# Router logits computed as 32×32 blocks with the gate as the stationary operand, then block-transposed on the vector engine

A Trainium2 kernel in raw Bass, reviewed for correctness before it was run.

## The reference

~~~python
import numpy as np
import jax
import jax.numpy as jnp
def _softmax(x, axis=-1):
    return jax.nn.softmax(x, axis=axis)
def _gelu(x):
    return jax.nn.gelu(x, approximate=True)
def _silu(x):
    return jax.nn.silu(x)
def _sigmoid(x):
    return jax.nn.sigmoid(x)
def _layernorm(x, axis=-1, eps=1e-05):
    m = jnp.mean(x, axis=axis, keepdims=True)
    v = jnp.var(x, axis=axis, keepdims=True)
    return (x - m) / jnp.sqrt(v + eps)
def _scatter_add(tgt, idx, src, axis=0):
    return tgt.at[idx].add(src)
def _segment_sum(src, seg, n):
    return jax.ops.segment_sum(src, seg, n)
kernel_name = 'mk_perceiver_d1_seqx_r4_9c2898'
def setup_inputs(seed: int=0):
    np.random.seed(seed)
    _w = jnp.asarray
    def _rec_inputs():
        import jax
        import jax.numpy as jnp
        _rk = jax.random.key(seed)
        x = -0.000125 + 0.9999 * jax.random.normal(jax.random.fold_in(_rk, 1), (16, 64, 1024), jnp.float32)
        _lenS = 64 - jax.random.randint(jax.random.fold_in(_rk, 7), (16,), 0, max(1, 64 // 4) + 1, jnp.int32)
        _lenS2 = 1024 - jax.random.randint(jax.random.fold_in(_rk, 8), (16,), 0, max(1, 1024 // 4) + 1, jnp.int32)
        _ctx_4096P = jax.random.normal(jax.random.fold_in(_rk, 11), (16, 16, 1024), jnp.float32)
        _ctx_4096c = jax.random.dirichlet(jax.random.fold_in(_rk, 511), 0.3 * jnp.ones((16,), jnp.float32), (16, 1024))
        _ctx_4096t = jnp.einsum('bsk,bkd->bsd', _ctx_4096c, _ctx_4096P)
        _ctx_4096t = _ctx_4096t * jax.lax.rsqrt(jnp.mean(jnp.square(_ctx_4096t)) + 1e-12) * 0.953939
        ctx_4096 = -5.72187e-05 + 0.999849 * (_ctx_4096t + 0.3 * jax.random.normal(jax.random.fold_in(_rk, 611), (16, 1024, 1024), jnp.float32))
        return (x, ctx_4096)
    x, ctx_4096 = _rec_inputs()
    def _L0_xattn_setup():
        import jax, jax.numpy as jnp
        import numpy as np
        QMIN = 0.0
        QMAX = 255.0
        def fake_quant(x, scale, zp):
            s = scale.reshape(())
            z = zp.reshape(())
            q = jnp.clip(jnp.round(x / s + z), QMIN, QMAX)
            return (q - z) * s
        key = jax.random.key(seed)
        k1, k2 = jax.random.split(key)
        B, M, K, N = (4, 512, 1024, 1024)
        x1 = jax.random.normal(k1, (B, M, K), dtype=jnp.float32)
        x2 = jax.random.normal(k2, (B, K, N), dtype=jnp.float32)
        x1_scale = jnp.full((1,), 8.0 / 255.0, dtype=jnp.float32)
        x1_zp = jnp.full((1,), 128.0, dtype=jnp.float32)
        x2_scale = jnp.full((1,), 8.0 / 255.0, dtype=jnp.float32)
        x2_zp = jnp.full((1,), 128.0, dtype=jnp.float32)
        return {'x1': x1, 'x2': x2, 'x1_scale': x1_scale, 'x1_zp': x1_zp, 'x2_scale': x2_scale, 'x2_zp': x2_zp}
    _L0_xattn_all = _L0_xattn_setup()
    _L0_xattn_in = {k: v for k, v in _L0_xattn_all.items() if k in ('x1_scale', 'x1_zp', 'x2_scale', 'x2_zp')}
    del _L0_xattn_all
    def _L0_attn_setup():
        import math
        import jax, jax.numpy as jnp
        import numpy as np
        NUM_HEADS = 32
        HIDDEN = 1024
        HEAD_DIM = HIDDEN // NUM_HEADS
        NEG_INF = -1e+30
        def _alibi_slopes(n: int) -> jnp.ndarray:
            cp2 = 2 ** math.floor(math.log2(n))
            base = 2.0 ** (-2.0 ** (-(math.log2(cp2) - 3)))
            slopes = base ** np.arange(1, cp2 + 1, dtype=np.float64)
            if cp2 != n:
                extra_base = 2.0 ** (-2.0 ** (-(math.log2(2 * cp2) - 3)))
                rem = min(cp2, n - cp2)
                extra = extra_base ** np.arange(1, 1 + 2 * rem, 2, dtype=np.float64)
                slopes = np.concatenate([slopes, extra])
            return jnp.asarray(slopes, dtype=jnp.float32)
        key = jax.random.key(seed)
        k1, k2, k3 = jax.random.split(key, 3)
        B, S = (2, 512)
        hidden_states = jax.random.normal(k1, (B, S, HIDDEN), dtype=jnp.float32)
        Wqkv = jax.random.normal(k2, (HIDDEN, NUM_HEADS * HEAD_DIM + 2 * HEAD_DIM), dtype=jnp.float32) * 0.02
        Wo = jax.random.normal(k3, (HIDDEN, HIDDEN), dtype=jnp.float32) * 0.02
        return {'hidden_states': hidden_states, 'Wqkv': Wqkv, 'Wo': Wo}
    _L0_attn_all = _L0_attn_setup()
    _L0_attn_in = {k: v for k, v in _L0_attn_all.items() if k in ('Wqkv', 'Wo')}
    del _L0_attn_all
    def _L0_ffn_setup():
        import jax, jax.numpy as jnp
        import numpy as np
        @jax.custom_vjp
        def ste_sign(w):
            return jnp.sign(w)
        def _ste_fwd(w):
            return (jnp.sign(w), w)
        def _ste_bwd(w, g):
            mask = ((w > -1) & (w < 1)).astype(g.dtype)
            return (g * mask,)
        ste_sign.defvjp(_ste_fwd, _ste_bwd)
        key = jax.random.key(seed)
        k = jax.random.split(key, 6)
        B, S, H, O, E = (4, 512, 1024, 1024, 8)
        return {'x': jax.random.normal(k[0], (B, S, H), dtype=jnp.float32), 'weight': jax.random.normal(k[1], (O, H), dtype=jnp.float32) * 0.02, 'bias': jax.random.normal(k[2], (O,), dtype=jnp.float32) * 0.02, 'gate_w': jax.random.normal(k[3], (E, H), dtype=jnp.float32) * 0.02, 'in_channel_scale': jax.random.normal(k[4], (E, H), dtype=jnp.float32), 'out_channel_scale': jax.random.normal(k[5], (E, O), dtype=jnp.float32)}
    _L0_ffn_all = _L0_ffn_setup()
    _L0_ffn_in = {k: v for k, v in _L0_ffn_all.items() if k in ('weight', 'bias', 'gate_w', 'in_channel_scale', 'out_channel_scale')}
    del _L0_ffn_all
    return {'x': x, 'ctx_4096': ctx_4096, 'L0_xattn_x1_scale': _L0_xattn_in['x1_scale'], 'L0_xattn_x1_zp': _L0_xattn_in['x1_zp'], 'L0_xattn_x2_scale': _L0_xattn_in['x2_scale'], 'L0_xattn_x2_zp': _L0_xattn_in['x2_zp'], 'L0_attn_Wqkv': _L0_attn_in['Wqkv'], 'L0_attn_Wo': _L0_attn_in['Wo'], 'L0_ffn_weight': _L0_ffn_in['weight'], 'L0_ffn_bias': _L0_ffn_in['bias'], 'L0_ffn_gate_w': _L0_ffn_in['gate_w'], 'L0_ffn_in_channel_scale': _L0_ffn_in['in_channel_scale'], 'L0_ffn_out_channel_scale': _L0_ffn_in['out_channel_scale']}
def reference(x, ctx_4096, L0_xattn_x1_scale, L0_xattn_x1_zp, L0_xattn_x2_scale, L0_xattn_x2_zp, L0_attn_Wqkv, L0_attn_Wo, L0_ffn_weight, L0_ffn_bias, L0_ffn_gate_w, L0_ffn_in_channel_scale, L0_ffn_out_channel_scale):
    import jax
    import jax.numpy as jnp
    def _L0_xattn_ref(x1, x2, x1_scale, x1_zp, x2_scale, x2_zp):
        import jax, jax.numpy as jnp
        import numpy as np
        QMIN = 0.0
        QMAX = 255.0
        def fake_quant(x, scale, zp):
            s = scale.reshape(())
            z = zp.reshape(())
            q = jnp.clip(jnp.round(x / s + z), QMIN, QMAX)
            return (q - z) * s
        q1 = fake_quant(x1, x1_scale, x1_zp)
        q2 = fake_quant(x2, x2_scale, x2_zp)
        return jnp.matmul(q1, q2)
    def _L0_attn_ref(hidden_states, Wqkv, Wo):
        import math
        import jax, jax.numpy as jnp
        import numpy as np
        NUM_HEADS = 32
        HIDDEN = 1024
        HEAD_DIM = HIDDEN // NUM_HEADS
        NEG_INF = -1e+30
        def _alibi_slopes(n: int) -> jnp.ndarray:
            cp2 = 2 ** math.floor(math.log2(n))
            base = 2.0 ** (-2.0 ** (-(math.log2(cp2) - 3)))
            slopes = base ** np.arange(1, cp2 + 1, dtype=np.float64)
            if cp2 != n:
                extra_base = 2.0 ** (-2.0 ** (-(math.log2(2 * cp2) - 3)))
                rem = min(cp2, n - cp2)
                extra = extra_base ** np.arange(1, 1 + 2 * rem, 2, dtype=np.float64)
                slopes = np.concatenate([slopes, extra])
            return jnp.asarray(slopes, dtype=jnp.float32)
        B, S, H = hidden_states.shape
        nH, d = (NUM_HEADS, HEAD_DIM)
        scale = d ** (-0.5)
        qkv = hidden_states @ Wqkv
        q = qkv[..., :nH * d].reshape(B, S, nH, d)
        k = qkv[..., nH * d:nH * d + d]
        v = qkv[..., nH * d + d:]
        scores = jnp.einsum('bqhd,bkd->bhqk', q, k) * scale
        pos_q = jnp.arange(S)[:, None]
        pos_k = jnp.arange(S)[None, :]
        slopes = _alibi_slopes(nH)
        alibi = slopes[:, None, None] * (pos_k - pos_q).astype(jnp.float32)
        causal = pos_k <= pos_q
        scores = jnp.where(causal[None, None], scores + alibi[None], NEG_INF)
        probs = jax.nn.softmax(scores, axis=-1)
        attn = jnp.einsum('bhqk,bkd->bqhd', probs, v).reshape(B, S, H)
        return attn @ Wo
    def _L0_ffn_ref(x, weight, bias, gate_w, in_channel_scale, out_channel_scale):
        import jax, jax.numpy as jnp
        import numpy as np
        @jax.custom_vjp
        def ste_sign(w):
            return jnp.sign(w)
        def _ste_fwd(w):
            return (jnp.sign(w), w)
        def _ste_bwd(w, g):
            mask = ((w > -1) & (w < 1)).astype(g.dtype)
            return (g * mask,)
        ste_sign.defvjp(_ste_fwd, _ste_bwd)
        B, S, H = x.shape
        xf = x.reshape(-1, H)
        router_logits = xf @ gate_w.T
        routing = jax.nn.softmax(router_logits.astype(jnp.float32), axis=1).astype(x.dtype)
        in_scale = routing @ in_channel_scale
        out_scale = routing @ out_channel_scale
        wb = ste_sign(weight)
        out = xf * in_scale @ wb.T * out_scale + bias
        return out.reshape(B, S, -1)
    x = x + _L0_xattn_ref(_layernorm(x, axis=-1), ctx_4096, L0_xattn_x1_scale, L0_xattn_x1_zp, L0_xattn_x2_scale, L0_xattn_x2_zp)
    x = x + _L0_attn_ref(_layernorm(x, axis=-1), L0_attn_Wqkv, L0_attn_Wo)
    x = x + _L0_ffn_ref(_layernorm(x, axis=-1), L0_ffn_weight, L0_ffn_bias, L0_ffn_gate_w, L0_ffn_in_channel_scale, L0_ffn_out_channel_scale)
    return x
_drawn_inputs = setup_inputs
def setup_inputs(seed=0):
    import zlib
    import numpy as np
    out = dict(_drawn_inputs(seed))
    spreads = {}
    factors = {'L0_attn_Wqkv': 8.0, 'L0_attn_Wo': 8.0, 'L0_ffn_bias': 64.0}
    for name, (base, spread) in spreads.items():
        noise = np.random.default_rng([zlib.crc32(name.encode()), seed]).standard_normal(out[name].shape)
        drawn = base * np.exp(spread * noise) if base else spread * noise
        out[name] = jnp.asarray(drawn.astype(out[name].dtype))
    for name, factor in factors.items():
        out[name] = (out[name] * factor).astype(out[name].dtype)
    return out
~~~

## The kernel before

This version passed the check below.

Parts that the change does not touch are left out, as marked.

~~~python
from contextlib import ExitStack
import numpy as np
import concourse.bass as bass
from concourse import mybir
F32 = mybir.dt.float32
F16 = mybir.dt.float16
BF16 = mybir.dt.bfloat16
U8 = mybir.dt.uint8
FP8 = mybir.dt.float8e4
I16 = mybir.dt.int16
I32 = mybir.dt.int32
ALU = mybir.AluOpType
ACT = mybir.ActivationFunctionType
AX = mybir.AxisListType
P = 128
B, S, H = 16, 64, 1024
TILES = B * S // P
NH, D = 32, 32
NQKV = NH * D + 2 * D
KT = H // P
E = 8
HALF = 512
EPS = 1e-5
NEG_INF = -1e30
SCALE = float(D) ** -0.5
C_W, C_LN, C_ATT, C_XS = 256.0, 1024.0, 16.0, 16.0
ITEMS = 8
RING = 4
BRING = 6
XBUFS = 4
BASE = 1024.0
BASE_PAIR = float(np.array([0x64006400], np.uint32).view(np.float32)[0])
def alibi_table():
    base = 2.0 ** (-2.0 ** (-(np.log2(NH) - 3)))
    slopes = (base ** np.arange(1, NH + 1, dtype=np.float64)).astype(np.float32)
    pos = np.arange(S, dtype=np.float32)
    d = pos[None, :] - pos[:, None]
    t = slopes.reshape(2, 2, 2, 2, 2).transpose(2, 0, 3, 1, 4).reshape(2, 1, NH // 2, 1) * d[None, :, None, :]
    t = np.where(d[None, :, None, :] <= 0, t, np.float32(NEG_INF))
    return np.ascontiguousarray(t.reshape(P, NH // 2 * S).astype(np.float32))
class Step:
    def __init__(self, i):
        self.i = i
        self.next = i + 1 < TILES
    def is_step(self, *steps):
        return self.i in steps
    def use(self, name):
        return TURNS[name, self.i - (name not in ("T10", "T11", "Tk")) + 2 * (name == "T0")]
    def bank(self, name):
        return self.use(name) % 2
    def turn(self, name):
        return self.use(name) // 2
def turns():
    def of(t, names):
        return [(n, t) for n in names.split()]
    uses = of(0, "T0") + of(1, "T0") + of(0, "T10 T11 Tk PT00 PT01") + of(1, "T10 T11")
    uses += of(0, "O0") + of(1, "Tk") + of(0, "PT10 PT11 O1")
    uses += of(1, "PT00 PT01 O0 PT10 PT11 O1")
    uses += of(0, "T20 T21 rl rT is0 is1")
    for i in range(2, TILES + 1):
        if i > 2:
            uses += of(i - 1, "PT00 PT01 O0 PT10 PT11 O1")
        uses += of(i, "T10 T11 Tk") if i < TILES else []
        uses += of(i - 1, "T20 T21 rl rT is0 is1")
    return {use: n for n, use in enumerate(uses)}
TURNS = turns()
class Chain:
    def __init__(self, e, sem):
        self.e, self.sem, self.n = e, sem, 0
    def link(self, ins):
        ins.then_inc(self.sem, 1)
        self.n += 1
        self.e.wait_ge(self.sem, self.n)
def run_steps(entry, step_0, step_1, opening, burst, tail):
    entry()
    step_0(Step(0))
    step_1(Step(1), Step(2))
    burst(Step(2))
    for i in range(3, TILES):
        opening(Step(i))
        burst(Step(i))
    tail(Step(TILES), Step(TILES + 1))
def at_least(e, sem, value):
    if value > 0:
        e.wait_ge(sem, value)
def build(nc, x, context, wqkv, wo, w_t, bias, quant_in, small_in, scales_in, alibi, out):
    ctx = ExitStack()
    with ctx:
        def sb(name, shape, dt):
            return ctx.enter_context(nc.sbuf_tensor(name, shape, dt))
        def sem(name):
            return ctx.enter_context(nc.semaphore(name))
        Wqkv = [sb(f"Wqkv_{p}", [P, KT, NQKV], F16) for p in ("hi", "lo")]
        Wo_hl = sb("Wo", [P, 2, KT, H], F16)
        Wo = [Wo_hl[:, p] for p in range(2)]
        sgn = sb("sgn", [P, KT, H], FP8)
        under_wo = Wo_hl[:, :, :, :].rearrange("p a k n -> p (a k n)").bitcast(F32)
        under_sgn = sgn[:, :, :].rearrange("p k n -> p (k n)").bitcast(F32)
        wqkv_raw = [under_wo[:, k * NQKV:(k + 1) * NQKV] for k in range(KT - 1)] + [under_sgn[:, 0:NQKV]]
        alibi_sb = sb("alibi_sb", [P, NH // 2 * S], F32)
        bias_sb = sb("bias_sb", [P, H], F32)
        small_sb = sb("small_sb", [P, 4 + KT * E], F32)
        gate_sb = small_sb[:, 4:].rearrange("p (k e) -> p k e", e=E)
        sign_sb, lower_sb, pair_sb = small_sb[0:4 * E, 0:1], small_sb[0:4 * E, 1:2], small_sb[:, 2:4]
        scales = sb("scales", [4 * E, 2, H], F16)
        insc, outsc = scales[:, 0, :], scales[:, 1, :]
        ident = sb("ident", [P, P], F32)
        ident_h = sb("ident_h", [P, P], F16)
        zfrac = sb("zfrac", [P, 3, S], BF16)
        zflag = sb("zflag", [P, 1], I32)
        consts = sb("consts", [P, 2], F32)
        quant = sb("quant", [P, 4], F32)
        (qS1, qZ1, qS2, qZ2) = (quant[:, k:k + 1] for k in range(4))
        qpar = sb("qpar", [P, 10], F32)
        (qR1, qR2, qZi, qF, qZ2s, qS12, qC, qKf, qT1, qT2) = (qpar[:, k:k + 1] for k in range(10))
        zi32 = sb("zi32", [P, 1], I32)
        ring = sb("ring", [P, RING, 2 * H], F32)
        b16 = sb("b16", [P, BRING, 2, H], F16)
        b8 = b16[:, :, :, :].rearrange("p c k n -> p c (k n)").bitcast(U8)\
            .rearrange("p c (n two) -> p c n two", two=2)[:, :, :, 0]
        bfill = b16[:, :, :, :].rearrange("p c k n -> p (c k n)").bitcast(F32)
        X = [sb(f"X{k}", [P, H], F32) for k in range(XBUFS)]
        XL = sb("XL", [P, H], F32)
        a16 = sb("a16", [P, H], F16)
        aq = a16[:, :].bitcast(I16)
        aT = sb("aT", [P, KT, P], F16)
        T16 = [sb(f"T16_{p}", [P, KT, P], F16) for p in ("hi", "lo")]
        XS = [sb(f"XS_{p}", [P, KT, P], F16) for p in ("hi", "lo")]
        ln2T = sb("ln2T", [P, KT, P], F32)
        attT = [sb(f"attT_{p}", [P, KT, P], F16) for p in ("hi", "lo")]
        k_sb = sb("k_sb", [P, P], F32)
        qT = [sb(f"qT_{p}", [P, 2, KT, S], F16) for p in ("hi", "lo")]
        kbd = [sb(f"kbd_{p}", [P, 2, 2 * S], F16) for p in ("hi", "lo")]
        vbd = [[sb(f"vbd{k}_{p}", [P, 2, 2 * D], F16) for p in ("hi", "lo")] for k in range(2)]
        Pr = sb("Pr", [P, 2, NH // 2 * S], F32)
        PT = [sb(f"PT_{p}", [P, 2, HALF], F16) for p in ("hi", "lo")]
        tok = sb("tok", [P, H], F32)
        st = [sb(f"st{k}", [P, 2, 6], F32) for k in range(3)]
        small = sb("small", [P, 21], F32)
        mv = [small[:, 2 * k:2 * k + 2] for k in range(3)]
        rstd = [small[:, 6 + 2 * k:8 + 2 * k] for k in range(3)]
        rowsum = small[:, 15:17]
        rs = small[:, 17:21]
        mx = sb("mx", [P, 2, 16], F32)
        rt = sb("rt", [P, 4 * E], F32)
        rstack = sb("rstack", [P, 4, E], F16)
        rT = sb("rT", [4 * E, P], F16)
        C = ctx.enter_context(nc.psum_tensor("C", [P, 2, HALF], F32))
        T = ctx.enter_context(nc.psum_tensor("T", [P, 2, HALF], F32))
        R = ctx.enter_context(nc.psum_tensor("R", [P, 4, HALF], F32))
        s_quant = sem("s_quant")
        s_const = sem("s_const")
        s_alibi = sem("s_alibi")
        s_bias = sem("s_bias")
        s_warm = sem("s_warm")
        s_ld = [sem(f"s_ld{k}") for k in range(RING)]
        s_rf = [sem(f"s_rf{k}") for k in range(RING)]
        s_lw = [sem(f"s_lw{k}") for k in range(KT)]
        s_x = [sem(f"s_x{k}") for k in range(2)]
        s_scales = sem("s_scales")
        s_out = sem("s_out")
        s_init = sem("s_init")
        s_prep = sem("s_prep")
        s_whi = sem("s_whi")
        s_wlo = sem("s_wlo")
        s_fill = sem("s_fill")
        s_ctx = sem("s_ctx")
        s_st = [sem(f"s_st{k}") for k in range(3)]
        s_rstd = [sem(f"s_rstd{k}") for k in range(3)]
        s_a = sem("s_a")
        s_row = sem("s_row")
        s_xc = sem("s_xc")
        s_T0 = sem("s_T0")
        s_aT = sem("s_aT")
        s_x1 = sem("s_x1sum")
        s_xl1 = sem("s_xl1")
        s_T1 = sem("s_T1")
        s_t1hi = sem("s_t1hi")
        s_kv = sem("s_kv")
        s_qT = sem("s_qT")
        s_k = sem("s_k")
        s_vhi = sem("s_vhi")
        s_v = sem("s_v")
        s_Tk = sem("s_Tk")
# ... lines 185 to 203 left out
        s_rl = sem("s_rl")
        s_nmx = sem("s_nmx")
        s_rexp = sem("s_rexp")
        s_rst = sem("s_rst")
        s_rT = sem("s_rT")
# ... lines 209 to 217 left out
        s_end = sem("s_end")
        s_free = [sem(f"s_free{k}") for k in range(2)]
        s_dve = sem("s_dve")
        s_step = sem("s_step")
# ... lines 222 to 259 left out
        last_sums = (R[:, 2, :], C[:, 0, 0:HALF // 2], C[:, 1, 0:HALF // 2])
        last_cols = (slice(0, HALF), slice(HALF, 3 * HALF // 2), slice(3 * HALF // 2, H))
        last_rows = (slice(0, 2), slice(2, 4), slice(4, KT))
        def last_scales(c):
            return R[:, 3, :] if c == 2 else T[:, Step(TILES).bank(f"is{c}"), 0:HALF // 2]
        block = ctx.enter_context(nc.Block())
        @block.sync
        def _(e):
# ... lines 268 to 282 left out
            def loads(t):
# ... lines 284 to 291 left out
                if t == 0:
                    for k in range(2):
                        e.dma_start(scales_raw[k], scales_in[:, k, :]).then_inc(s_scales, 16)
                    e.dma_start(small_sb[:, :], small_in).then_inc(s_const, 16)
                load_context(t, 6, 2)
                if t > 3:
# ... lines 298 to 305 left out
            for k in range(KT // 2):
                load_piece(k, weight_uses("ffn"), weight_piece(k), wt_v[:, 2 * k:2 * k + 2, :])
            e.dma_start(bias_sb[:, :], bias.rearrange("(o n) -> o n", o=1).broadcast_to([P, H]))\
                .then_inc(s_bias, 16)
            for t in range(2, TILES):
# ... lines 311 to 313 left out
            e.wait_ge(s_y, (TILES - 1) * 2)
            store(TILES - 2, slice(0, H))
            for n in range(2):
                e.wait_ge(s_y, (TILES - 1) * 2 + n + 1)
# ... lines 318 to 323 left out
        def _(e):
            chain = Chain(e, s_pool)
            link = chain.link
            e.memset(rs[:, 3:4], 0.0).then_inc(s_warm, 1)
            e.memset(bfill[:, BRING * H // 2:], BASE_PAIR).then_inc(s_fill, 1)
            for m in (ident, ident_h):
# ... lines 330 to 354 left out
            def total(t, n):
                cols, x_t = slice(n * HALF, (n + 1) * HALF), X[t % XBUFS]
                e.wait_ge(s_fe, t * 2 + n + 1)
                if n == 0:
# ... lines 359 to 434 left out
        def _(e):
# ... lines 436 to 443 left out
            def conv(t, c):
# ... lines 445 to 448 left out
                e.activation(b8[:, c % BRING, :], ring[:, slot, :], ACT.Identity, scale=qR2,
                             bias=qZ2).then_inc(s_rf[slot], 1)
            def wqkv_hi(first, count):
                for k in range(first, first + count):
# ... lines 453 to 464 left out
            def exp(t, h, b):
                e.wait_ge(s_sub[b], t * 2 + h + 1)
                e.activation(heads(h, b), heads(h, b), ACT.Exp).then_inc(s_exp, 1)
            def outscale_copy(s):
                t = s.i - 2
# ... lines 470 to 503 left out
                             scale=dq).then_inc(s_k, 1)
            def v_copy(s):
                e.wait_ge(s_kv, s.i + 1)
                at_least(e, s_pv, (s.i - 1) * 4)
                hi, _ = vbd[s.i % 2]
                for b in range(2):
                    for h in range(2):
                        last = e.activation(hi[h * S:(h + 1) * S, b, h * D:(h + 1) * D],
                                            C[b * S:(b + 1) * S, 0, D:2 * D], ACT.Identity, scale=dq)
                last.then_inc(s_vhi, 1)
            def t2_copy(s, c):
                m = s.i - 1
                e.wait_ge(s_T2, m * 2 + c + 1)
                hi_part(ln2T[:, 4 * c:4 * c + 4, :].rearrange("p k t -> p (k t)"),
                        T[:, s.bank(f"T2{c}"), :], 1.0, s_free[s.bank(f"T2{c}")])
            def q_hi(s, c):
                e.wait_ge(s_qT, s.i * 2 + c + 1)
                at_least(e, s_sc, s.i * 2)
                hi_part(qT[0][:, :, 4 * c:4 * c + 4, :].rearrange("p b g t -> p b (g t)"),
                        query_to(s.i, c).rearrange("p (b q) -> p b q", b=2), dq, s_qhi)
            def k_hi(s):
                e.wait_ge(s_Tk, s.i + 1)
                if s.is_step(0):
                    e.wait_ge(s_const, 16)
                at_least(e, s_sc, s.i * 2)
                for j in range(2):
                    last = e.activation(kbd[0][:, :, j * S:(j + 1) * S],
                                        T[:, s.bank("Tk"), 0:P].rearrange("p (b k) -> p b k", b=2),
                                        ACT.Identity, scale=pair_sb[:, j:j + 1])
                last.then_inc(s_khi, 1)
            def t0_copy(s):
                bank = s.bank("T0")
                e.wait_ge(s_T0, s.i + 2)
                at_least(e, s_ctx, s.i * 4 + 4)
                e.activation(aT[:, :, :].rearrange("p k t -> p (k t)"), T[:, bank, :].bitcast(F16),
                             ACT.Identity).then_inc(s_free[bank], 1)
            def router_exp(s):
                m = s.i - 1
                e.wait_ge(s_nmx, m + 1)
                e.activation(rt[:, E:2 * E], rt[:, 0:E], ACT.Exp, bias=rs[:, 0:1]).then_inc(s_rexp, 1)
            def rt_copy(s):
                m = s.i - 1
                e.wait_ge(s_rT, m + 1)
                at_least(e, s_os, m)
                hi_part(rT[:, :], T[0:4 * E, s.bank("rT"), :].bitcast(F16)[:, 0:P], 1.0,
                        s_free[s.bank("rT")])
            def xs_hi(s, c):
                m = s.i - 1
                e.wait_ge(s_xs, m * 2 + c + 1)
                if c == 0:
                    at_least(e, s_ffn, m * 2)
                hi_part(XS[0][:, 4 * c:4 * c + 4, :], ln2T[:, 4 * c:4 * c + 4, :], 1.0, s_xshi)
            e.dma_start(X[0][:, :], x_v[0]).then_inc(s_x[0], 16)
            e.wait_ge(s_warm, 1)
            e.wait_ge(s_fill, 2)
            e.activation(rs[:, 2:3], rs[:, 3:4], ACT.Identity)
            e.wait_ge(s_prep, 1)
            def entry():
                conv(0, 0)
                conv(0, 1)
                conv(0, 2)
                t0_copy(Step(-1))
                conv(0, 3)
                conv(0, 4)
                conv(0, 5)
            def step_0(s):
                conv(0, 6)
                conv(0, 7)
                wqkv_hi(0, 2)
                t0_copy(s)
                wqkv_hi(2, 2)
                t1_hi(s, 0)
                t1_hi(s, 1)
                wqkv_hi(4, 4)
                for c in range(4):
                    conv(1, c)
                k_copy(s)
                q_hi(s, 0)
                k_hi(s)
# ... lines 583 to 697 left out
            def tail(s, last):
# ... lines 699 to 713 left out
                for c, rows in enumerate(last_rows):
                    e.wait_ge(s_xs, t * 2 + c + 1)
                    hi_part(XS[0][:, rows, :], ln2T[:, rows, :], 1.0, s_xshi)
                outscale_copy(last)
            run_steps(entry, step_0, step_1, opening, burst, tail)
        @block.vector
        def _(e):
# ... lines 721 to 734 left out
            link(e.reciprocal(qR1, qS1))
            link(e.tensor_scalar(zi32[:, :], qZ1, 0.0, 255.0, ALU.max, ALU.min))
            link(e.tensor_copy(qZi, zi32[:, :]))
            link(e.tensor_tensor(qF, qZi, qZ1, ALU.subtract))
# ... lines 739 to 786 left out
            def norm0_quant(t):
                link(e.tensor_scalar(aq, aq, 0.0, 255.0, ALU.max, ALU.min))
                at_least(e, s_xc, t)
                e.tensor_scalar(a16[:, :], aq, qZi, None, ALU.subtract, ALU.add,
# ... lines 791 to 810 left out
            def t1_lo(s, c):
                bank = s.bank(f"T1{c}")
                e.wait_ge(s_t1hi, s.i * 2 + c + 1)
                sl = slice(4 * c, 4 * c + 4)
                lo_part(T16[1][:, sl, :].rearrange("p k t -> p (k t)"), T[:, bank, :],
                        T16[0][:, sl, :].rearrange("p k t -> p (k t)"), C_LN, s_free[bank])
            def v_lo(s):
                e.wait_ge(s_vhi, s.i + 1)
                hi, lo = vbd[s.i % 2]
                for b in range(2):
                    for h in range(2):
                        at = (slice(h * S, (h + 1) * S), b, slice(h * D, (h + 1) * D))
                        last = e.scalar_tensor_tensor(lo[at], C[b * S:(b + 1) * S, 0, D:2 * D],
                                                      1.0 / (C_W * C_LN), hi[at],
                                                      ALU.mult, ALU.subtract)
                last.then_inc(s_v, 1)
# ... lines 827 to 830 left out
            def k_lo(s):
                bank = s.bank("Tk")
                e.wait_ge(s_khi, s.i + 1)
                for j in range(2):
                    at = (slice(None), slice(None), slice(j * S, (j + 1) * S))
                    last = e.scalar_tensor_tensor(kbd[1][at], T[:, bank, 0:P]
                                                  .rearrange("p (b k) -> p b k", b=2),
                                                  pair_sb[:, j:j + 1], kbd[0][at],
                                                  ALU.mult, ALU.subtract)
                last.then_inc(s_free[bank], 1)
            def scores_in(t, h, b):
                e.wait_ge(s_sc, t * 2 + h + 1)
# ... lines 843 to 849 left out
            def row_max(t, h, b):
                e.wait_ge(s_stt, piece(t, h, b) + 1)
                e.tensor_reduce(of_heads(h, b), by_head(h, b), AX.X, ALU.max).then_inc(s_mx, 1)
            def row_sum(t, h, b):
                e.wait_ge(s_exp, piece(t, h, b) + 1)
                link(e.tensor_reduce(of_heads(h, b), by_head(h, b), AX.X, ALU.add))
                e.reciprocal(of_heads(h, b), of_heads(h, b)).then_inc(s_rcp, 1)
            def pt_lo(s, h, b):
                bank = s.bank(f"PT{h}{b}")
                e.wait_ge(s_pthi, piece(s.i - 1, h, b) + 1)
                lo_part(PT[1][:, b, :], T[:, bank, :], PT[0][:, b, :], 1.0, s_free[bank])
            def o_lo(s, h):
                bank = s.bank(f"O{h}")
                e.wait_ge(s_ohi, (s.i - 1) * 2 + h + 1)
                for b in range(2):
                    last = e.scalar_tensor_tensor(
                        attT_half(1, h)[:, b, :, :],
                        T[:, bank, b * 256:(b + 1) * 256].rearrange("p (g t) -> p g t", t=S),
                        C_ATT, attT_half(0, h)[:, b, :, :], ALU.mult, ALU.subtract)
                last.then_inc(s_free[bank], 1)
            def x2(s, n):
                m = s.i - 1
                x_m = X[m % XBUFS]
                e.wait_ge(s_wo, m * 2 + n + 1)
                cols = slice(n * HALF, (n + 1) * HALF)
                e.scalar_tensor_tensor(x_m[:, cols], project_to(m, n), 1.0 / (C_W * C_ATT), x_m[:, cols],
                                       ALU.mult, ALU.add).then_inc(s_x2, 1)
                e.wait_ge(s_x2, m * 2 + n + 1)
                if n == 0:
                    half_stats(2, x_m, 0)
                else:
                    stats(2, x_m, (1,))
            def last_norm2(m):
                e.wait_ge(s_T1, TILES * 2)
                e.wait_ge(s_rstd[2], m + 1)
                for n in range(2):
                    cols = slice(n * HALF, (n + 1) * HALF)
                    e.tensor_scalar(tok[:, cols], X[m % XBUFS][:, cols], mv[2][:, 0:1],
                                    rstd[2][:, 1:2], ALU.subtract, ALU.mult).then_inc(s_xl2, 1)
            def norm2(s):
                m = s.i - 1
                at_least(e, s_y, (s.i - 1) * 2)
                norm(2, m, XL, X[m % XBUFS], lambda ins: ins.then_inc(s_xl2, 1))
            def router_max(s):
                m, bank = s.i - 1, s.bank("rl")
                e.wait_ge(s_rl, m + 1)
                e.tensor_copy(rt[:, 0:E], T[:, bank, 0:E]).then_inc(s_free[bank], 1)
                e.wait_ge(s_free[bank], s.turn("rl") + 1)
                e.tensor_reduce(rs[:, 0:1], rt[:, 0:E], AX.X, ALU.max, negate=True).then_inc(s_nmx, 1)
            def router_probs(s):
                m = s.i - 1
                e.wait_ge(s_rexp, m + 1)
                link(e.tensor_reduce(rs[:, 1:2], rt[:, E:2 * E], AX.X, ALU.add))
                link(e.reciprocal(rs[:, 2:3], rs[:, 1:2]))
                link(e.tensor_scalar(rt[:, 2 * E:3 * E], rt[:, E:2 * E], rs[:, 2:3], None, ALU.mult))
                at_least(e, s_rT, m)
                r2 = rt[:, 2 * E:3 * E].unsqueeze(1).broadcast_to([P, 2, E])
                link(e.tensor_copy(rstack[:, 0:2, :], r2))
                e.tensor_tensor(rstack[:, 2:4, :], r2, rstack[:, 0:2, :], ALU.subtract)\
                    .then_inc(s_rst, 1)
            def xs(s, c):
                m, bank, sl = s.i - 1, s.bank(f"is{c}"), slice(4 * c, 4 * c + 4)
                e.wait_ge(s_is, m * 2 + c + 1)
                rows = ln2T[:, sl, :].rearrange("p k t -> p (k t)")
                e.scalar_tensor_tensor(rows, T[:, bank, :], C_XS, rows, ALU.mult, ALU.mult)\
                    .then_inc(s_xs, 1)
            def xs_lo(s, c):
                m, bank, sl = s.i - 1, s.bank(f"is{c}"), slice(4 * c, 4 * c + 4)
                e.wait_ge(s_xshi, m * 2 + c + 1)
                lo_part(XS[1][:, sl, :], ln2T[:, sl, :], XS[0][:, sl, :], 1.0, s_free[bank])
            def result(s, n):
                t = s.i - 2
                cols = slice(n * HALF, (n + 1) * HALF)
                e.wait_ge(s_ose, t + 1)
                e.wait_ge(s_ffn, t * 2 + n + 1)
                e.scalar_tensor_tensor(XL[:, cols], ffn_to(t, n), 1.0 / C_XS, XL[:, cols],
                                       ALU.mult, ALU.mult).then_inc(s_fe, 1)
            def last_xs(c):
                e.wait_ge(s_is, (TILES - 1) * 2 + c + 1)
                rows = ln2T[:, last_rows[c], :].rearrange("p k t -> p (k t)")
                e.scalar_tensor_tensor(rows, last_scales(c), C_XS, rows, ALU.mult, ALU.mult)                    .then_inc(s_xs, 1)
            def last_xs_lo(c):
                e.wait_ge(s_xshi, (TILES - 1) * 2 + c + 1)
                rows = last_rows[c]
                lo_part(XS[1][:, rows, :], ln2T[:, rows, :], XS[0][:, rows, :], 1.0, s_xslo)
            def last_result(n):
                cols = last_cols[n]
                e.wait_ge(s_ose, TILES)
# ... lines 938 to 1100 left out
        def _(e):
# ... lines 1102 to 1108 left out
            def bank_for(s, name):
                bank = s.bank(name)
                at_least(e, s_free[bank], s.turn(name))
                return bank
            def emptied(s, name):
                e.wait_ge(s_free[s.bank(name)], s.turn(name) + 1)
            def split_product(dst, lhs, rhs, first, last):
                e.matmul(dst, lhs[0], rhs[0], start=first, stop=False)
                e.matmul(dst, lhs[0], rhs[1], start=False, stop=False)
                return e.matmul(dst, lhs[1], rhs[0], start=False, stop=last)
            def t0(s):
                bank = bank_for(s, "T0")
                e.wait_ge(s_a, s.i + 2)
                for k in range(KT):
                    at = slice(k * P, (k + 1) * P)
                    last = e.transpose(T[:, bank, :].bitcast(F16)[:, at], a16[:, at], ident_h[:, :])
                last.then_inc(s_T0, 1)
            def context(t, pair):
# ... lines 1127 to 1173 left out
            def query(s, n, ks=range(KT)):
# ... lines 1175 to 1180 left out
                for k in ks:
                    rows = [t[:, k, :].rearrange("p (b t) -> p b t", b=2) for t in T16]
                    for g in range(4):
                        dst = query_to(s.i, n).rearrange("p (b g t) -> p g b t", b=2, t=S)[:, g]
                        at = (4 * n + g) * P
                        hi, lo = (w[:, k, at:at + P] for w in Wqkv)
                        e.matmul(dst, hi, rows[0], start=k == 0 and g == 0, stop=False,
                                 skip_group_check=True)
                        e.matmul(dst, hi, rows[1], start=False, stop=False, skip_group_check=True)
                        last = e.matmul(dst, lo, rows[0], start=False, stop=k == KT - 1,
                                        skip_group_check=True)
                if ks[-1] == KT - 1:
                    last.then_inc(s_qT, 1)
# ... lines 1194 to 1196 left out
            def scores(s, h):
# ... lines 1198 to 1204 left out
                for b in range(2):
                    for n in range(2):
                        groups = slice(4 * h + 2 * n, 4 * h + 2 * n + 2)
                        cols = slice((2 * b + n) * P, (2 * b + n + 1) * P)
                        for x, y in ((0, 0), (0, 1), (1, 0)):
                            for r in range(2):
                                rows = slice(64 * r, 64 * r + 64)
                                lhs = qT[x][rows, b, groups, :].rearrange("p g t -> p (g t)")
                                last = e.matmul(scores_to(s.i, h)[:, r, cols], lhs, kbd[y][rows, b, :],
# ... lines 1214 to 1225 left out
                            last = e.matmul(T[64 * r:64 * r + 64, bank, b * 256:(b + 1) * 256],
                                            vbd[m % 2][x][:, b, :], PT[y][:, b, r * 256:(r + 1) * 256],
                                            start=x + y == 0, stop=x == 1)
                    last.then_inc(s_pv, 1)
            def project(s, n, ks):
                m = s.i - 1
                if k_low(ks):
                    emptied(s, "O0")
                    if m == 0:
                        e.wait_ge(s_qlo, 3 + n)
                    elif m == 1:
                        e.wait_ge(s_stt, piece(1, 0, 1) + 1)
                    else:
                        e.wait_ge(s_ose, m)
                else:
                    emptied(s, "O1")
                for k in ks:
                    if m == 0 and n == 0:
                        e.wait_ge(s_rf[k // 2], weight_uses("wo") + 1)
                    last = split_product(project_to(m, n), [t[:, k, :] for t in attT],
                                         [w[:, k, n * HALF:(n + 1) * HALF] for w in Wo],
                                         k == 0, k == KT - 1)
                if k == KT - 1:
                    last.then_inc(s_wo, 1)
            def t2(s):
                m = s.i - 1
                rows = tok if m == TILES - 1 else XL
                e.wait_ge(s_xl2, m + 1)
                for c in range(2):
                    if c == 1 and m == TILES - 1:
                        e.wait_ge(s_xl2, m + 2)
                    transposes(s, f"T2{c}", [rows[:, k * P:(k + 1) * P] for k in range(4 * c, 4 * c + 4)],
                               s_T2)
            def router(s):
                bank = bank_for(s, "rl")
                emptied(s, "T20")
                for k in range(KT):
                    if k == KT // 2:
                        emptied(s, "T21")
                    last = e.matmul(T[:, bank, 0:E], ln2T[:, k, :], gate_sb[:, k, :],
                                    start=k == 0, stop=k == KT - 1)
                last.then_inc(s_rl, 1)
            def router_t(s):
                bank = bank_for(s, "rT")
                e.wait_ge(s_rst, s.i)
                e.transpose(T[0:4 * E, bank, :].bitcast(F16)[:, 0:P],
                            rstack[:, :, :].rearrange("p a e -> p (a e)"), ident_h[:, :])\
                    .then_inc(s_rT, 1)
            def inscale(s, c):
                bank = bank_for(s, f"is{c}")
                if c == 0:
                    emptied(s, "rT")
                    if s.is_step(1):
                        e.wait_ge(s_prep, 3)
                for k in range(4):
                    at = (4 * c + k) * P
                    last = e.matmul(T[:, bank, k * P:(k + 1) * P], insc[:, at:at + P], rT[:, :],
                                    start=True, stop=True)
                last.then_inc(s_is, 1)
            def outscale(s, n):
                if s.i <= TILES:
                    emptied(Step(s.i - 1), f"is{n}")
                if s.is_step(2):
                    e.wait_ge(s_x2, 3 + n)
                elif s.i <= TILES:
                    e.wait_ge(s_stt, piece(s.i - 1, 1, 1) + 1)
                elif n == 0:
                    e.wait_ge(s_x2, TILES * 2)
                ins = e.matmul(R[:, n, :], rT[:, :], outsc[:, n * HALF:(n + 1) * HALF],
                               start=True, stop=True)
                if n == 1:
                    ins.then_inc(s_os, 1)
            def ffn(s, n, ks):
                if s.is_step(2) and n == 0 and k_low(ks):
                    e.wait_ge(s_stt, piece(1, 1, 1) + 1)
                if n == 0 and s.i <= TILES:
                    emptied(Step(s.i - 1), "is0" if ks[0] < KT // 2 else "is1")
                if s.i == TILES and n == 0:
                    e.wait_ge(s_v, TILES)
                for k in ks:
# ... lines 1306 to 1311 left out
            def last_inscale(s, c):
# ... lines 1313 to 1317 left out
                for k in range(rows.start, rows.stop):
                    at = (k - rows.start) * P
                    last = e.matmul(last_scales(c)[:, at:at + P], insc[:, k * P:(k + 1) * P],
                                    rT[:, :], start=True, stop=True)
                last.then_inc(s_is, 1)
            def last_ffn(n, chunks):
# ... lines 1324 to 1444 left out
                else:
                    ffn(Step(TILES), 0, low[:2])
                scores(s, 1)
            def tail(s, last):
                ffn(s, 0, low[2:])
                pt(s, 0, 0)
                ffn(s, 0, high[:1])
                pt(s, 0, 1)
                ffn(s, 0, high[1:])
                outscale(s, 0)
                outscale(s, 1)
                ffn(s, 1, low[:1])
                pv(s, 0)
                ffn(s, 1, low[1:])
                project(s, 0, low)
                pt(s, 1, 0)
                pt(s, 1, 1)
                project(s, 1, low)
                pv(s, 1)
                ffn(s, 1, high[:2])
                project(s, 0, high)
                project(s, 1, high)
                ffn(s, 1, high[2:3])
                t2(s)
                router(s)
                ffn(s, 1, high[3:])
                router_t(s)
                for c in range(3):
                    last_inscale(s, c)
                outscale(last, 0)
                outscale(last, 1)
                for n in range(3):
                    last_ffn(n, [0])
                for n in range(3):
                    last_ffn(n, [1, 2])
            run_steps(entry, step_0, step_1, opening, burst, tail)
_INS = ["x", "ctx_4096", "L0_attn_Wqkv", "L0_attn_Wo", "L0_ffn_weight", "L0_ffn_bias"]
_SCALARS = ["L0_xattn_x1_scale", "L0_xattn_x1_zp", "L0_xattn_x2_scale", "L0_xattn_x2_zp"]
def small_table(gate_w):
    t = np.zeros((P, 4 + KT * E), np.float32)
    rows = np.arange(P)
    lower = rows[:4 * E] // E % 2
    t[:4 * E, 0] = 1 - 2 * lower
    t[:4 * E, 1] = lower
    t[:, 2] = rows // D % 2 == 0
    t[:, 3] = rows // D % 2 == 1
    t[:, 4:] = gate_w.T.reshape(KT, P, E).transpose(1, 0, 2).reshape(P, KT * E)
    return t
def kernel(**inputs):
    import concourse.bacc as bacc
    from concourse.bass_utils import run_bass_kernel_spmd
    arrays = {n: np.asarray(inputs[n]) for n in _INS}
    arrays["L0_ffn_weight"] = arrays["L0_ffn_weight"].T
    quant = np.concatenate([np.asarray(inputs[n]).reshape(1) for n in _SCALARS])
    arrays["quant_in"] = np.tile(quant[None, :], (P, 1))
    arrays["small_in"] = small_table(np.asarray(inputs["L0_ffn_gate_w"]))
    scales = [np.asarray(inputs[n]) for n in ("L0_ffn_in_channel_scale", "L0_ffn_out_channel_scale")]
    arrays["scales_in"] = np.tile(np.stack(scales, axis=1), (4, 1, 1))
    arrays["alibi"] = alibi_table()
    arrays = {n: np.ascontiguousarray(a) for n, a in arrays.items()}
    nc = bacc.Bacc("TRN2", target_bir_lowering=False, num_devices=1)
    args = [nc.dram_tensor(n, a.shape, mybir.dt.from_np(a.dtype), kind="ExternalInput").ap()
            for n, a in arrays.items()]
    out = nc.dram_tensor("out", (B, S, H), F32, kind="ExternalOutput").ap()
    build(nc, *args, out)
    r = run_bass_kernel_spmd(nc, [arrays], core_ids=[0])
    return r.results[0]["out"]
~~~

## The change

The router matmul used each 128-token slab of `ln2T` as the stationary operand and streamed only eight gate columns past it. The change swaps the operands. The gate is zero-padded to 32 columns and held stationary, and the tokens stream in four blocks of 32, each block writing its own 32-partition strip of the PSUM bank. One vector-engine 32×32 block transpose then replaces the plain copy out of PSUM and restores the token-per-partition layout in a new tile `rl`, which the max and the exp read.

~~~diff
--- before.py
+++ after.py
@@ -24,8 +24,9 @@
 NEG_INF = -1e30
 SCALE = float(D) ** -0.5
 C_W, C_LN, C_ATT, C_XS = 256.0, 1024.0, 16.0, 16.0
 ITEMS = 8
+BLOCK = 32
 RING = 4
 BRING = 6
 XBUFS = 4
 BASE = 1024.0
@@ -98,10 +99,10 @@
         under_sgn = sgn[:, :, :].rearrange("p k n -> p (k n)").bitcast(F32)
         wqkv_raw = [under_wo[:, k * NQKV:(k + 1) * NQKV] for k in range(KT - 1)] + [under_sgn[:, 0:NQKV]]
         alibi_sb = sb("alibi_sb", [P, NH // 2 * S], F32)
         bias_sb = sb("bias_sb", [P, H], F32)
-        small_sb = sb("small_sb", [P, 4 + KT * E], F32)
-        gate_sb = small_sb[:, 4:].rearrange("p (k e) -> p k e", e=E)
+        small_sb = sb("small_sb", [P, 4 + KT * BLOCK], F32)
+        gate_sb = small_sb[:, 4:].rearrange("p (k e) -> p k e", e=BLOCK)
         sign_sb, lower_sb, pair_sb = small_sb[0:4 * E, 0:1], small_sb[0:4 * E, 1:2], small_sb[:, 2:4]
         scales = sb("scales", [4 * E, 2, H], F16)
         insc, outsc = scales[:, 0, :], scales[:, 1, :]
         ident = sb("ident", [P, P], F32)
@@ -141,8 +142,9 @@
         rstd = [small[:, 6 + 2 * k:8 + 2 * k] for k in range(3)]
         rowsum = small[:, 15:17]
         rs = small[:, 17:21]
         mx = sb("mx", [P, 2, 16], F32)
+        rl = sb("rl", [P, BLOCK], F32)
         rt = sb("rt", [P, 4 * E], F32)
         rstack = sb("rstack", [P, 4, E], F16)
         rT = sb("rT", [4 * E, P], F16)
         C = ctx.enter_context(nc.psum_tensor("C", [P, 2, HALF], F32))
@@ -539,9 +541,9 @@
                              ACT.Identity).then_inc(s_free[bank], 1)
             def router_exp(s):
                 m = s.i - 1
                 e.wait_ge(s_nmx, m + 1)
-                e.activation(rt[:, E:2 * E], rt[:, 0:E], ACT.Exp, bias=rs[:, 0:1]).then_inc(s_rexp, 1)
+                e.activation(rt[:, E:2 * E], rl[:, 0:E], ACT.Exp, bias=rs[:, 0:1]).then_inc(s_rexp, 1)
             def rt_copy(s):
                 m = s.i - 1
                 e.wait_ge(s_rT, m + 1)
                 at_least(e, s_os, m)
@@ -892,11 +894,11 @@
                 norm(2, m, XL, X[m % XBUFS], lambda ins: ins.then_inc(s_xl2, 1))
             def router_max(s):
                 m, bank = s.i - 1, s.bank("rl")
                 e.wait_ge(s_rl, m + 1)
-                e.tensor_copy(rt[:, 0:E], T[:, bank, 0:E]).then_inc(s_free[bank], 1)
+                e.transpose(rl[:, :], T[:, bank, 0:BLOCK]).then_inc(s_free[bank], 1)
                 e.wait_ge(s_free[bank], s.turn("rl") + 1)
-                e.tensor_reduce(rs[:, 0:1], rt[:, 0:E], AX.X, ALU.max, negate=True).then_inc(s_nmx, 1)
+                e.tensor_reduce(rs[:, 0:1], rl[:, 0:E], AX.X, ALU.max, negate=True).then_inc(s_nmx, 1)
             def router_probs(s):
                 m = s.i - 1
                 e.wait_ge(s_rexp, m + 1)
                 link(e.tensor_reduce(rs[:, 1:2], rt[:, E:2 * E], AX.X, ALU.add))
@@ -1261,10 +1263,12 @@
                 emptied(s, "T20")
                 for k in range(KT):
                     if k == KT // 2:
                         emptied(s, "T21")
-                    last = e.matmul(T[:, bank, 0:E], ln2T[:, k, :], gate_sb[:, k, :],
-                                    start=k == 0, stop=k == KT - 1)
+                    for j in range(P // BLOCK):
+                        at = slice(j * BLOCK, (j + 1) * BLOCK)
+                        last = e.matmul(T[at, bank, 0:BLOCK], gate_sb[:, k, :], ln2T[:, k, at],
+                                        start=k == 0, stop=k == KT - 1)
                 last.then_inc(s_rl, 1)
             def router_t(s):
                 bank = bank_for(s, "rT")
                 e.wait_ge(s_rst, s.i)
@@ -1480,16 +1484,18 @@
             run_steps(entry, step_0, step_1, opening, burst, tail)
 _INS = ["x", "ctx_4096", "L0_attn_Wqkv", "L0_attn_Wo", "L0_ffn_weight", "L0_ffn_bias"]
 _SCALARS = ["L0_xattn_x1_scale", "L0_xattn_x1_zp", "L0_xattn_x2_scale", "L0_xattn_x2_zp"]
 def small_table(gate_w):
-    t = np.zeros((P, 4 + KT * E), np.float32)
+    t = np.zeros((P, 4 + KT * BLOCK), np.float32)
     rows = np.arange(P)
     lower = rows[:4 * E] // E % 2
     t[:4 * E, 0] = 1 - 2 * lower
     t[:4 * E, 1] = lower
     t[:, 2] = rows // D % 2 == 0
     t[:, 3] = rows // D % 2 == 1
-    t[:, 4:] = gate_w.T.reshape(KT, P, E).transpose(1, 0, 2).reshape(P, KT * E)
+    gate = np.zeros((P, KT, BLOCK), np.float32)
+    gate[:, :, :E] = gate_w.T.reshape(KT, P, E).transpose(1, 0, 2)
+    t[:, 4:] = gate.reshape(P, KT * BLOCK)
     return t
 def kernel(**inputs):
     import concourse.bacc as bacc
     from concourse.bass_utils import run_bass_kernel_spmd
~~~

## The check

The check is the build for the chip, then a run in the instruction-level simulator with its race detector on. The run must end, and the outputs must be finite and agree with the reference within bounds. The ways it can end:

A. it passes
B. a data race: two accesses to the same memory (SBUF, PSUM or DRAM) that nothing orders, a PSUM bank conflict among them
C. a semaphore race: a wait that different increments can meet, or an increment or clear that is not ordered with a wait and can change what the wait sees
D. deadlock or hang: instructions wait on each other for ever, whether the build finds the cycle, the simulator stops, or the run times out
E. NaN or inf turns up in an output or on the way
F. wrong values: finite, but they differ from the reference by more than the check allows
G. a read of memory that was never written or still holds another tile's data, or an access out of bounds
H. the build refuses the kernel: no space, an operand or instruction that the hardware rules do not allow, or a check of the builder such as low-precision accumulation
I. the chip stops the program with an error

## The review, before the run

**Layout.** For block j the matmul computes `gate_sb[:, k, :].T @ ln2T[:, k, at]`. Partition 32j+e, column t therefore holds the logit of expert e for token 32j+t. `e.transpose(rl[:, :], T[:, bank, 0:BLOCK])` transposes each 32×32 block within its own strip, so `rl[32j+t, e]` is that logit. `rl[:, 0:E]` has the layout that `rt[:, 0:E]` had.

**Host table.** `gate[:, :, :E]` receives the same `[P, KT, E]` array as before. The reshape to `KT * BLOCK` matches `rearrange("p (k e) -> p k e", e=BLOCK)`. Columns 0 to 3 of `small_sb` do not move, so `sign_sb`, `lower_sb` and `pair_sb` are unaffected.

**Uninitialised reads.** The transpose reads 128 partitions by 32 columns. Four strips of 32 rows by 32 columns cover exactly that. Experts 8 to 31 have zero weights and give zeros, and nothing reads `rl[:, 8:32]`.

**Accumulation.** Four groups are open at once in one bank, interleaved inside the k loop, each with `start=k == 0`. This would be fatal if they shared partitions. The Trainium skill's PSUM page says a starting matmul clears the written-bits of its bank only on the quadrants it writes. Block j writes only quadrant j, so block 1's start leaves block 0's bits alone. Each group gets eight matmuls, one start and one stop. No `skip_group_check` is passed, but the groups are regular and disjoint.

**Bank ownership.** `bank_for(s, "rl")` still precedes the first write. `last.then_inc(s_rl, 1)` sits on the last matmul (k=7, j=3). Matmuls complete in program order, so one increment covers all 32. The vector engine waits `s_rl` at m+1. The transpose makes the single `s_free[bank]` increment that the copy made, so every turn count holds.

**`rl` ordering.** The reduction waits for `s_free[bank]` at `s.turn("rl") + 1`, which orders it after the transpose. `router_exp` waits `s_nmx`, raised by that reduction. On the next trip the transpose overwrites `rl` only after `router_probs` waited `s_rexp` at m+1 on the same engine, so the earlier exp has read it. `rt[:, 0:E]` is now unused and harmless.

**`ln2T` and gate inputs.** The `emptied` waits on `T20` and `T21` still stand at k=0 and k=4. The constant load still reaches the PE through the `s_const` wait in `k_hi` at step 0, as before.

**SBUF space.** `small_sb` grows from 272 to 1040 bytes per partition and `rl` adds 128, so 896 more. Summing every visible `sb(...)` after the change gives 212,604 bytes against about 208 KiB (212,992). Rounding each tensor to 32 bytes adds 196, giving 212,800. That leaves 192 bytes for anything the builder reserves for constants, so it fits narrowly. The estimate assumes the omitted lines allocate nothing.

**Operand rules.** The output strips start at partitions 0, 32, 64 and 96. The Trainium skill's TensorE page lists all four as legal column tiles, and 32 rows at 96 stay within 128. Less certain is whether the builder derives the tile for start 96 and for fp32 operands. The visible offset PSUM outputs are fp16 products at 0 and 64. The vector engine may read PSUM, the output is fp32 in SBUF, and both dimensions are multiples of 32. The skill's transpose figures are for bf16 and SBUF sources, so fp32 from PSUM is plausible rather than proved.

**Numerics.** The same fp32 products accumulate over the same eight chunks of K. Zero padding adds nothing to the real logits.

The place that deserves the least trust is `e.matmul(T[at, bank, 0:BLOCK], ...)` at partition 96 in fp32. The 192-byte SBUF margin comes next. Both would appear as a refusal at build time.

Chances: A 0.64, B 0.03, C 0.01, D 0.02, E 0.01, F 0.05, G 0.02, H 0.21, I 0.01.

Forecast: A

## The result

The version passed the check. It also gave the right result on a Trainium2 chip.

## An earlier try

An earlier version of this change read memory that it had not written, or went out of bounds:

~~~text
RuntimeError: Attempt to read data for sbuf tensor rt (id: 57) accessed memory that's uninitialized
~~~

From that version to this one:

~~~diff
--- before.py
+++ after.py
@@ -536,19 +536,19 @@
             def t0_copy(s):
                 bank = s.bank("T0")
                 e.wait_ge(s_T0, s.i + 2)
                 at_least(e, s_ctx, s.i * 4 + 4)
                 e.activation(aT[:, :, :].rearrange("p k t -> p (k t)"), T[:, bank, :].bitcast(F16),
                              ACT.Identity).then_inc(s_free[bank], 1)
             def router_exp(s):
                 m = s.i - 1
                 e.wait_ge(s_nmx, m + 1)
-                e.activation(rt[:, E:2 * E], rt[:, 0:E], ACT.Exp, bias=rs[:, 0:1]).then_inc(s_rexp, 1)
+                e.activation(rt[:, E:2 * E], rl[:, 0:E], ACT.Exp, bias=rs[:, 0:1]).then_inc(s_rexp, 1)
             def rt_copy(s):
                 m = s.i - 1
                 e.wait_ge(s_rT, m + 1)
                 at_least(e, s_os, m)
                 hi_part(rT[:, :], T[0:4 * E, s.bank("rT"), :].bitcast(F16)[:, 0:P], 1.0,
                         s_free[s.bank("rT")])
             def xs_hi(s, c):
                 m = s.i - 1
                 e.wait_ge(s_xs, m * 2 + c + 1)
~~~

## Which parts matter

Each of these was run through the same check:

- the change without its part at lines 896 to 898 (from `e.tensor_copy(rt[:, 0:E], T[:, bank, 0:E]).then_inc(s_free[bank], 1)`) of the kernel before: read memory that it had not written, or went out of bounds ("RuntimeError: Attempt to read data for sbuf tensor rl (id: 56) accessed memory that's uninitialized")
- the change without its part at lines 1265 to 1266 (from `last = e.matmul(T[:, bank, 0:E], ln2T[:, k, :], gate_sb[:, k, :],`) of the kernel before: was refused by the build ("AssertionError: matmul output free dimension mismatch: expected 32 (rhs free dimension), but got 8 /   line 1482, in _: run_steps(entry, step_0, step_1, opening, burst, tail) /   line 78, in run_steps: step_1(Step(1), Step(2))")

## Why

**The four groups in one bank.** The k loop interleaves four accumulation groups, each opened by `start=k == 0`. The line `e.matmul(T[at, bank, 0:BLOCK], gate_sb[:, k, :], ln2T[:, k, at],` sends block j to partitions 32j to 32j+31, which is one quadrant. A start clears written-bits only in the quadrant it writes, by the rule the review cites, so no block disturbs another. `query` is the contrast. Its four groups lie side by side in columns on the same partitions, so it uses `start=k == 0 and g == 0`. Copying that form here would leave quadrants 1 to 3 without a start, and they could add to stale sums (not run). Four groups placed by columns with `start=k == 0` would clear each other's bits (not run).

**The layout.** The matmul leaves expert e of token 32j+t at partition 32j+e, column t. `e.transpose(rl[:, :], T[:, bank, 0:BLOCK])` turns each 32×32 block in place, so `rl[32j+t, e]` holds that logit. A full 128-row transpose is not needed, because every block already sits in the strip of its own tokens. A plain copy in place of the transpose would put experts in partitions, and the max and exp would work on the wrong axis (not run).

**The widths.** Padding the gate to 32 columns has to go together with a change to the router matmul, which here is the swap of operands. The run that kept the old matmul beside the padded gate was refused: "matmul output free dimension mismatch: expected 32 (rhs free dimension), but got 8". The padding columns are zeros from `small_table`, and no line shown reads `rl[:, 8:32]`.

**The readers of the new tile.** Moving the logits from `rt[:, 0:E]` to `rl` moves one writer and two readers, and the readers are on two engines. The earlier try moved the vector engine's part but left `router_exp` on `rt[:, 0:E]`, which nothing wrote any more. It stopped with "Attempt to read data for sbuf tensor rt (id: 57) accessed memory that's uninitialized". The run that left out the transpose part failed the other way: the exp read `rl`, which nothing wrote. These two runs decide that the writer and the exp must move together.

**Order.** One `s_rl` increment follows the last of the 32 matmuls, as one followed the last of eight before. The transpose makes the same single `s_free[bank]` increment as the copy did, and the reduction waits for it at `s.turn("rl") + 1`. The exp waits on `s_nmx`, which that reduction raises. `router_probs` waits on `s_rexp`, so the next transpose cannot overwrite `rl` while the exp still reads it. The call order is in lines left out, but `rt[:, 0:E]` had this same lifetime in the version that passed.

**Space.** The visible tensors come to 212,604 bytes per partition. The build accepted the kernel, so they fit.

**Not settled.** No run isolates the start flags, the padding values or the semaphore counts. Those rest on the code and the written-bit rule, with the pass as agreement. Nothing shown measures whether the router became faster.

## On a chip

This version gave the right result on a Trainium2 chip, so the fp32 column tile at partition 96, the per-quadrant starts and the fp32 block transpose out of PSUM hold there for these inputs. That rests on the stated chip result. Nothing shown covers other inputs, or PSUM left in another state by an earlier kernel.

## The review in hindsight

The forecast was right. Two steps decided it. One worked out that block j touches only quadrant j, so four starts in one bank are harmless. The other followed `rl` through the transpose, the reduction, the exp and the next trip, and noted that `rt[:, 0:E]` had no use left. That second check is the one the earlier try needed: a search for `rt[:, 0:E]` would have found `router_exp` still reading it.

One weak spot is the weight on H, 0.21. It came mainly from fp32 at start partition 96. The review had found 96 among the legal column tiles, so the doubt left was whether the builder would derive that tile for fp32. The 192-byte space margin was a fairer reason for caution. Its sum and its rounding agree with the declarations shown, though the builder's own rounding is not.

The closing of the `rl` overwrite also relies on `router_probs` running before the next `router_max`. The review did not say that this call order stands in omitted lines.

## What to carry to other kernels

When a result moves to a new tile, search for every reader of the old name on every engine: both half-moved versions here ended in an uninitialised read, one of the old tile and one of the new. When matmul operands are swapped, change the output width, the padding and the layout step together. Interleaved accumulation groups in one PSUM bank may each carry a start only if they lie in different 32-partition quadrants.
